# A change to a kernel

A Trainium2 kernel in raw Bass. Each change is traced through the code before it is run; then its result is given, and at the end why.

## The inputs

From the reference program:

~~~python
kernel_name = 'mk_vit_tower_d1_tok_img512_r4_fbbe28'
~~~

The reference program's inputs, by name, type and shape:

~~~text
x: float32 [8, 1, 128, 128]
L0_tok_W1_w: float32 [128, 256]
L0_tok_W1_b: float32 [128]
L0_tok_W1_sw: float32 [128, 256]
L0_tok_W1_sb: float32 [128]
L0_tok_W2_w: float32 [128, 256]
L0_tok_W2_b: float32 [128]
L0_tok_W2_sw: float32 [128, 256]
L0_tok_W2_sb: float32 [128]
L0_tok_W3_w: float32 [128, 128]
L0_tok_W3_b: float32 [128]
L0_tok_eps_in1: float32 [256]
L0_tok_eps_out1: float32 [128]
L0_tok_eps_in2: float32 [256]
L0_tok_eps_out2: float32 [128]
L0_attn_Wqkv: float32 [384, 128]
L0_attn_bqkv: float32 [384]
L0_attn_Wproj: float32 [128, 128]
L0_attn_bproj: float32 [128]
L0_ffn_ln_g: float32 [128]
L0_ffn_ln_b: float32 [128]
L0_ffn_wg_group: float32 [128, 4]
L0_ffn_wg_inner: float32 [4, 128, 8]
L0_ffn_W1: float32 [4, 8, 128, 512]
L0_ffn_b1: float32 [4, 8, 512]
L0_ffn_W2: float32 [4, 8, 512, 128]
L0_ffn_b2: float32 [4, 8, 128]
L0_ffn_gln_g: float32 [4, 128]
L0_ffn_gln_b: float32 [4, 128]
~~~

## The kernel

This version passes the check below. Parts that the changes do not touch are left out, as marked.

~~~python
from contextlib import ExitStack
import numpy as np
import concourse.bass as bass
from concourse import mybir
F32 = mybir.dt.float32
F16 = mybir.dt.float16
ALU = mybir.AluOpType
ACT = mybir.ActivationFunctionType
AX = mybir.AxisListType
P = 128
IMG, PIX, PATCH = 8, 128, 16
SIDE = PIX // PATCH
L = SIDE * SIDE
N = IMG * L
NC = N // P
FEAT = PATCH * PATCH
KF = FEAT // P
D = 128
HEADS = 8
HD = D // HEADS
G, E, H = 4, 8, 512
HC = H // P
SETS = G + 1
EPS = 1e-5
TINY = 2.0 ** -60
WCOLS = HC + 2 * H
WSPLIT = 4
AHEAD = 2
STEPS = E * HC
LAG = 6
OUT_LAG = 2
RING = 8
ACT_HIGH = (0, 2)
BACK_STEP = 9
Y_ROOT_STEP = 18
# ... lines 36 to 41 stand in the diff
        where[name] = slice(at, at + width)
        at += width
# ... lines 44 to 50 stand in the diff
TOK_AT, TOK_W = columns(TOK_PARTS)
MID_AT, MID_W = columns(MID_PARTS)
FFN_AT, FFN_W = columns(FFN_PARTS)
def vit_tower(nc, tok_in, x_in, mid_in, ffn_in, experts, out):
    ctx = ExitStack()
    with ctx:
        def sb(name, shape, dt=F32):
            return ctx.enter_context(nc.sbuf_tensor(name, shape, dt))
        def sem(name):
            return ctx.enter_context(nc.semaphore(name))
        bank = [ctx.enter_context(nc.psum_tensor(f"bank{i}", [P, 512], F32)) for i in range(8)]
# ... lines 62 to 65 left out
        ffn = sb("ffn", [P, FFN_W])
        def tk(name):
            return tok[:, TOK_AT[name]]
        def md(name):
            return mid[:, MID_AT[name]]
        def ff(name):
            return ffn[:, FFN_AT[name]]
# ... lines 73 to 81 left out
        gate_u = sb("gate_u", [P, N])
        gate_n = sb("gate_n", [P, N])
        gate_d = sb("gate_d", [P, N])
        gate_r = sb("gate_r", [P, N])
        gated = sb("gated", [P, N])
        pe_b3 = sb("pe_b3", [P, D])
        h0 = sb("h0", [P, NC, D])
        h0_bproj = sb("h0_bproj", [P, NC, D])
        stats = sb("stats", [P, NC, 6])
        mv = sb("mv", [P, NC, 2])
        small = sb("small", [P, 8, NC])
        xhat = sb("xhat", [P, NC, D])
        xhatT = sb("xhatT", [P, N])
        rot_a = sb("rot_a", [P, 2, N])
        rot_b = sb("rot_b", [P, 2, N])
        qkT = sb("qkT", [P, 2, N])
# ... lines 98 to 109 stand in the diff
        zhat = sb("zhat", [P, NC, D])
        inpT = sb("inpT", [P, N])
        zT = sb("zT", [P, N])
        z_hi = sb("z_hi", [P, N], F16)
        z_lo = sb("z_lo", [P, N], F16)
# ... lines 115 to 122 left out
        gatesT = sb("gatesT", [SETS * E, N])
        out_acc = sb("out_acc", [P, NC, D])
        w_stage = sb("w_stage", [P, E, WCOLS])
        w_hi = sb("w_hi", [P, WSPLIT, 2 * H], F16)
        w_lo = sb("w_lo", [P, WSPLIT, 2 * H], F16)
# ... lines 128 to 142 stand in the diff
        iw_landed = [sem(f"iw_landed{i}") for i in range(E)]
        gates_stored, out_stored = sem("gates_stored"), sem("out_stored")
        dve_chain, act_chain, pool_chain = sem("dve_chain"), sem("act_chain"), sem("pool_chain")
        noise_ready, noise_root = sem("noise_ready"), sem("noise_root")
        weights_noisy = sem("weights_noisy")
        gate_mm, inner_mm = sem("gate_mm"), sem("inner_mm")
        cap_ready, u_ready = sem("cap_ready"), sem("u_ready")
        denom_ready, denom_inverse = sem("denom_ready"), sem("denom_inverse")
        gated_ready, h0_mm, h0_ready = sem("gated_ready"), sem("h0_mm"), sem("h0_ready")
        h0b_ready = sem("h0b_ready")
        var_ready, root_ready = sem("var_ready"), sem("root_ready")
        xhat_ready, xhatT_mm, xhatT_ready = sem("xhat_ready"), sem("xhatT_mm"), sem("xhatT_ready")
        qk_mm, v_mm = sem("qk_mm"), sem("v_mm")
# ... lines 156 to 163 stand in the diff
        inp_ready, inpT_mm, inpT_ready = sem("inp_ready"), sem("inpT_mm"), sem("inpT_ready")
        zhat_ready, zT_mm, zT_ready = sem("zhat_ready"), sem("zT_mm"), sem("zT_ready")
        z_hi_ready, z_lo_ready = sem("z_hi_ready"), sem("z_lo_ready")
        logits_mm, gap_ready, gap_exp = sem("logits_mm"), sem("gap_ready"), sem("gap_exp")
        gates_ready, gatesT_mm, gatesT_ready = sem("gates_ready"), sem("gatesT_mm"), sem("gatesT_ready")
        b2_mm, moe_seeded, seed_out_mm = sem("b2_mm"), sem("moe_seeded"), sem("seed_out_mm")
        w_hi_ready, w_lo_ready = sem("w_hi_ready"), sem("w_lo_ready")
        up_done, relu_done = sem("up_done"), sem("relu_done")
        act_hi_done = sem("act_hi_done")
# ... lines 173 to 179 stand in the diff
        def wide(ap, shape):
            return ap.to_broadcast(shape)
        def reuse(eng, signal, count):
            if not isinstance(count, int) or count > 0:
                eng.wait_ge(signal, count)
        @block.sync
        def _(sync):
# ... lines 187 to 190 left out
            sync.dma_start(ffn[:], ffn_in).then_inc(ffn_landed, 16)
# ... lines 192 to 194 left out
            sync.dma_start(gates_dram[:, :], gatesT[0:G * E, :]).then_inc(gates_stored, 16)
            sync.wait_ge(gates_stored, 16)
            for e in range(E):
                sync.dma_start(iw_rows[:, e, :], gates_dram[e:e + 1, :].to_broadcast([P, N])).then_inc(iw_landed[e], 16)
            with sync.Fori(1, G) as g:
                for e in range(E):
                    expert = sync.snap(g * E + e)
                    through, biased = sync.snap(g * E + (e + 1 - E)), sync.snap(g * STEPS + (HC * (e + 1) - STEPS))
                    sync.wait_ge(relu_done, biased)
                    sync.sem_inc(held, 1)
                    sync.dma_start(w_stage[:, e, :], experts[bass.ds(expert, 1), :, :].squeeze(0)).then_inc(w_landed[e], 16)
                    sync.wait_ge(o_gated_ready, through)
                    sync.sem_inc(held, 1)
                    sync.dma_start(iw_rows[:, e, :], gates_dram[bass.ds(expert, 1), :].to_broadcast([P, N])).then_inc(iw_landed[e], 16)
            for e in range(AHEAD):
# ... lines 210 to 218 stand in the diff
            pe.wait_ge(weights_noisy, 1)
            wn = w_noisy[:].rearrange("p (k w h) -> p k w h", k=KF, w=2)
            for w, done in ((0, gate_mm), (1, inner_mm)):
                for k in range(KF):
                    mm = nc.tensor.matmul(bank[w][:], wn[:, k, w, :], patches[:, k, :], start=(k == 0), stop=(k == KF - 1))
                mm.then_inc(done, 1)
            pe.wait_ge(mid_landed, 16)
            pe.wait_ge(gated_ready, 1)
            for c in range(NC):
                mm = nc.tensor.matmul(bank[2][:, c * P:(c + 1) * P], gated[:, c * P:(c + 1) * P], md("w3T"), start=True, stop=True)
            mm.then_inc(h0_mm, 1)
            for c in range(NC):
                pe.wait_ge(xhat_ready, c + 1)
                mm = nc.tensor.transpose(bank[3][:, c * P:(c + 1) * P], xhat[:, c, :], ident)
            mm.then_inc(xhatT_mm, 1)
            pe.wait_ge(xhatT_ready, 1)
            for i in range(4):
                w = mid[:, MID_AT["wqkvT"].start + i * D:MID_AT["wqkvT"].start + (i + 1) * D]
                nc.tensor.matmul(bank[4 + i][:], w, xhatT[:], start=True, stop=True).then_inc(qk_mm, 1)
# ... lines 238 to 245 stand in the diff
            pe.wait_ge(k_heads_dve, DVE_HEADS)
            pe.wait_ge(k_heads_act, HEADS - DVE_HEADS)
            pe.wait_ge(h0_ready, 1)
            for c in range(NC):
                for half in range(2):
                    b = 2 * c + half
                    mm = nc.tensor.matmul(bank[2 + c][half * L:(half + 1) * L, :], qkT[:, 0, b * L:(b + 1) * L],
                                          k_heads[:, b].rearrange("p h k -> p (h k)"), start=True, stop=True)
                mm.then_inc(scores_mm, 1)
# ... lines 255 to 277 stand in the diff
            mm.then_inc(zT_mm, 1)
            for c in range(NC):
                pe.wait_ge(inp_ready, c + 1)
                mm = nc.tensor.transpose(bank[4][:, c * P:(c + 1) * P], inp[:, c, :], ident)
            mm.then_inc(inpT_mm, 1)
            pe.wait_ge(ffn_landed, 16)
            pe.wait_ge(inpT_ready, 1)
            for c in range(NC):
                nc.tensor.matmul(bank[6][:, c * G:(c + 1) * G], inpT[:, c * P:(c + 1) * P], ff("wg"), start=True, stop=True)
            pe.wait_ge(zT_ready, 1)
            for c in range(NC):
                mm = nc.tensor.matmul(bank[6][:, 128 + c * G * E:128 + (c + 1) * G * E], zT[:, c * P:(c + 1) * P], ff("wgi"), start=True, stop=True)
            mm.then_inc(logits_mm, 1)
            def up(g, s):
# ... lines 292 to 296 left out
                cols = slice(c * P, (c + 1) * P)
                nc.tensor.matmul(bank[c][:], w_hi[:, e % WSPLIT, cols], z_hi[:], start=True, stop=False)
                nc.tensor.matmul(bank[c][:], w_hi[:, e % WSPLIT, cols], z_lo[:], start=False, stop=False)
                nc.tensor.matmul(bank[c][:], w_lo[:, e % WSPLIT, cols], z_hi[:], start=False, stop=True).then_inc(up_done, 1)
            def down(g, s):
                e, c = divmod(s, HC)
                pe.wait_ge(split_done, g * STEPS + (s + 1))
                if c == 0:
                    reuse(pe, o_gated_ready, g * E + (e - 1))
                cols = slice(H + c * D, H + (c + 1) * D)
                o = bank[4 + e % 2]
                nc.tensor.matmul(o[:], w_hi[:, e % WSPLIT, cols], h_hi[:, e % 2, c, :], start=(c == 0), stop=False)
                nc.tensor.matmul(o[:], w_hi[:, e % WSPLIT, cols], h_lo[:, e % 2, c, :], start=False, stop=False)
                nc.tensor.matmul(o[:], w_lo[:, e % WSPLIT, cols], h_hi[:, e % 2, c, :], start=False, stop=(c == HC - 1)).then_inc(down_done, 1)
# ... lines 311 to 319 stand in the diff
                    mm = nc.tensor.transpose(bank[7][0:SETS * E, c * P:(c + 1) * P], gates[:, c].rearrange("p s e -> p (s e)"), ident)
                mm.then_inc(gatesT_mm, 1)
            def moe_bias(g):
                pe.wait_ge(gatesT_ready, 1)
                if g >= 2:
                    pe.wait_ge(moe_seeded, g - 1)
                b2 = ffn[0:SETS * E, FFN_AT["b2"].start + g * D:FFN_AT["b2"].start + (g + 1) * D]
                nc.tensor.matmul(bank[6 + g % 2][:], b2, gatesT[:], start=True, stop=True).then_inc(b2_mm, 1)
            def out_bias():
                pe.wait_ge(moe_seeded, G)
                for c in range(NC):
                    mm = nc.tensor.matmul(bank[7][:, c * P:(c + 1) * P], gatesT[:, c * P:(c + 1) * P],
                                          ffn[0:SETS * E, FFN_AT["gln_b"]], start=True, stop=True)
                mm.then_inc(seed_out_mm, 1)
            def group(g):
                for s in range(STEPS):
                    if isinstance(g, int):
# ... lines 337 to 346 left out
                        if s == SEED_STEP + 4 * G:
                            out_bias()
                    else:
                        up(g, s)
                        down(g, s - LAG)
                        if s == BACK_STEP:
                            back(g)
            group(0)
            with pe.Fori(1, G) as g:
# ... lines 356 to 362 stand in the diff
            def link(ins):
                chain[0] += 1
                ins.then_inc(act_chain, 1)
                act.wait_ge(act_chain, chain[0])
            def root(src, tmp, dst, ready):
                link(nc.scalar.activation(tmp, src, ACT.Ln))
                nc.scalar.activation(dst, tmp, ACT.Exp, scale=-0.5).then_inc(ready, 1)
            def split_hi(e):
                nc.scalar.activation(w_hi[:, e % WSPLIT, :], w_stage[:, e, HC:], ACT.Copy).then_inc(w_hi_ready, 1)
# ... lines 372 to 375 left out
            nc.scalar.activation(gate_u[:], gate_cap[:], ACT.Exp).then_inc(u_ready, 1)
            act.wait_ge(denom_ready, 1)
            link(nc.scalar.activation(gate_cap[:], gate_d[:], ACT.Ln))
            nc.scalar.activation(gate_r[:], gate_cap[:], ACT.Exp, scale=-1.0).then_inc(denom_inverse, 1)
# ... lines 380 to 382 left out
            act.wait_ge(var_ready, 1)
            root(small[:, 0, :], small[:, 1, :], small[:, 2, :], root_ready)
            act.wait_ge(xhatT_mm, 1)
            nc.scalar.activation(xhatT[:], bank[3][:], ACT.Copy).then_inc(xhatT_ready, 1)
            act.wait_ge(k_ready, 1)
# ... lines 388 to 401 stand in the diff
            for c in range(NC):
                nc.scalar.activation(inp[:, c, :], h1[:, c, :], ACT.Identity, scale=small[:, 6, c:c + 1], bias=small[:, 2, c:c + 1]).then_inc(inp_ready, 1)
            act.wait_ge(inpT_mm, 1)
            nc.scalar.activation(inpT[:], bank[4][:], ACT.Copy).then_inc(inpT_ready, 1)
            act.wait_ge(zT_ready, 1)
            nc.scalar.activation(z_hi[:], zT[:], ACT.Copy).then_inc(z_hi_ready, 1)
            act.wait_ge(gap_ready, 1)
            nc.scalar.activation(top[:, 5, :], top[:, 4, :], ACT.Exp).then_inc(gap_exp, 1)
            def y_root(g):
# ... lines 411 to 413 left out
                nc.scalar.activation(y_small[:, 1, :], y_small[:, 0, :], ACT.Ln).then_inc(y_root_ready, 1)
                act.wait_ge(y_root_ready, 2 * g - 1)
                nc.scalar.activation(y_small[:, 2, :], y_small[:, 1, :], ACT.Exp, scale=-0.5).then_inc(y_root_ready, 1)
            def group(g):
                for s in range(STEPS):
                    e, c = divmod(s, HC)
                    if isinstance(g, int) and s == LAG + 1:
                        act.wait_ge(gatesT_mm, 1)
                        nc.scalar.activation(gatesT[:], bank[7][0:SETS * E, :], ACT.Copy).then_inc(gatesT_ready, 1)
# ... lines 423 to 427 left out
                    act.wait_ge(up_done, g * STEPS + (s + 1))
                    reuse(act, split_done, g * STEPS + (s + 1 - RING))
                    nc.scalar.activation(relu[:, s % RING, :], bank[c][:], ACT.Relu, bias=w_stage[:, e, c:c + 1]).then_inc(relu_done, 1)
                    if c in ACT_HIGH:
                        reuse(act, down_done, g * STEPS + (s + 1 - 2 * HC))
                        act.wait_ge(relu_done, g * STEPS + (s + 1))
                        nc.scalar.activation(h_hi[:, e % 2, c, :], relu[:, s % RING, :], ACT.Copy).then_inc(act_hi_done, 1)
# ... lines 435 to 439 left out
            y_root(G)
        @block.gpsimd
        def _(pool):
            def split_lo(e):
                nc.gpsimd.tensor_tensor(w_lo[:, e % WSPLIT, :], w_stage[:, e, HC:], w_hi[:, e % WSPLIT, :], ALU.subtract).then_inc(w_lo_ready, 1)
            for e in range(AHEAD):
                pool.wait_ge(w_hi_ready, e + 1)
                split_lo(e)
            pool.wait_ge(mid_landed, 16)
            pool.wait_ge(h0_ready, 1)
# ... lines 450 to 460 stand in the diff
            nc.gpsimd.tensor_tensor(out_acc[:], h1[:], inp[:], ALU.add).then_inc(out_seeded, 1)
            def sum_output(g, e):
                if isinstance(g, int):
                    g, e = g + e // E, e % E
                if isinstance(g, int) and g == 0 and e in (0, E - 1):
                    pool.wait_ge(moe_seeded, G if e else 1)
                pool.wait_ge(o_gated_ready, g * E + (e + 1))
                if not (isinstance(g, int) and g == 0 and e == 0):
                    pool.wait_ge(o_summed, g * E + e)
                if isinstance(g, int):
                    acc = moeT[:, g, :]
                else:
                    acc = moeT[:, bass.ds(g + e // E, 1), :].rearrange("p a n -> p (a n)")
                pool.sem_inc(held, 1)
                nc.gpsimd.tensor_tensor(moe_sumT[:] if e % E == E - 1 else acc, acc, o_gated[:, e % 2, :], ALU.add).then_inc(o_summed, 1)
            def group(g):
                for e in range(E):
                    if not isinstance(g, int) or e >= OUT_LAG:
                        sum_output(g, e - OUT_LAG)
                    pool.wait_ge(w_hi_ready, g * E + (e + AHEAD + 1))
                    split_lo((e + AHEAD) % E)
# ... lines 482 to 488 stand in the diff
            chain = [0]
            def link(ins):
                chain[0] += 1
                ins.then_inc(dve_chain, 1)
                dve.wait_ge(dve_chain, chain[0])
            def newton(ve, y, t, out_):
# ... lines 495 to 504 stand in the diff
                nc.vector.tensor_scalar(small[:, 0, :], mv[:, :, 1], EPS, None, ALU.add).then_inc(var_ready, 1)
            dve.wait_ge(tok_landed, 16)
            link(nc.vector.scalar_tensor_tensor(noise_abs[:], tok[:, 0:NOISE], -1.0, tok[:, 0:NOISE], ALU.mult, ALU.max))
            nc.vector.tensor_scalar(noise_abs[:], noise_abs[:], TINY, None, ALU.max).then_inc(noise_ready, 1)
            dve.wait_ge(noise_root, 1)
            link(nc.vector.tensor_tensor(noise_f[:], tok[:, 0:NOISE], noise_log[:], ALU.mult))
# ... lines 511 to 513 left out
            nc.vector.tensor_tensor(b_noisy[:], tk("sb"), f_out, ALU.mult).then_inc(dve_chain, 1)
# ... lines 515 to 518 left out
            for i in range(KF * 2):
                cols = slice(i * D, (i + 1) * D)
                ins = nc.vector.scalar_tensor_tensor(w_noisy[:, cols], w_noise[:, cols], f_in[:, i:i + 1], tk("w")[:, cols], ALU.mult, ALU.add)
            ins.then_inc(weights_noisy, 1)
# ... lines 523 to 525 left out
            nc.vector.tensor_scalar(gate_cap[:], bank[0][:], b_noisy[:, 0:1], 20.0, ALU.add, ALU.min).then_inc(cap_ready, 1)
            link(nc.vector.tensor_scalar(gate_in[:], bank[0][:], b_noisy[:, 0:1], None, ALU.add))
            dve.wait_ge(u_ready, 1)
            link(nc.vector.scalar_tensor_tensor(gate_n[:], gate_u[:], 2.0, gate_u[:], ALU.add, ALU.mult))
            nc.vector.tensor_scalar(gate_d[:], gate_n[:], 2.0, None, ALU.add).then_inc(denom_ready, 1)
            dve.wait_ge(inner_mm, 1)
            link(nc.vector.scalar_tensor_tensor(gate_in[:], bank[1][:], b_noisy[:, 1:2], gate_in[:], ALU.add, ALU.mult))
            link(nc.vector.tensor_tensor(gate_n[:], gate_n[:], gate_in[:], ALU.mult))
            dve.wait_ge(denom_inverse, 1)
            nc.vector.tensor_tensor(gated[:], gate_n[:], gate_r[:], ALU.mult).then_inc(gated_ready, 1)
# ... lines 536 to 542 stand in the diff
                nc.vector.tensor_scalar(xhat[:, c, :], h0[:, c, :], mv[:, c, 0:1], small[:, 6, c:c + 1], ALU.subtract, ALU.mult).then_inc(xhat_ready, 1)
            for n, (i, name, table) in enumerate([(0, "q", "cos"), (0, "qs", "sin"), (1, "k", "cos"), (1, "ks", "sin")]):
                src = {"q": 0, "qs": 1, "k": 2, "ks": 3}[name]
                dst = rot_a if table == "cos" else rot_b
                dve.wait_ge(qk_mm, src + 1)
                turned = (nc.vector.scalar_tensor_tensor(dst[:, i, :].rearrange("p (b l) -> p b l", b=IMG), bank[4 + src][:].rearrange("p (b l) -> p b l", b=IMG),
                                                    mid[:, MID_AT["bqkv"].start + src:MID_AT["bqkv"].start + src + 1],
                                                    md(table).unsqueeze(1).to_broadcast([P, IMG, L]), ALU.add, ALU.mult))
# ... lines 551 to 555 left out
                else:
                    link(turned)
                    nc.vector.tensor_tensor(qkT[:, i, :], rot_a[:, i, :], rot_b[:, i, :], ALU.add).then_inc(k_ready, 1)
                    dve.wait_ge(k_ready, 1)
                    for h in range(DVE_HEADS):
                        nc.vector.tensor_scalar(k_heads[:, :, h, :], qkT[:, 1, :].rearrange("p (b l) -> p b l", b=IMG),
                                                mid[:, MID_AT["headmask"].start + h:MID_AT["headmask"].start + h + 1], None, ALU.mult).then_inc(k_heads_dve, 1)
            for i in range(2):
# ... lines 564 to 600 stand in the diff
            flat = lambda t: t[:].rearrange("p c s e -> p (c s) e")
            spread = lambda ap: ap.unsqueeze(2).to_broadcast([P, NC * SETS, E])
            order = ff("order").unsqueeze(1).to_broadcast([P, NC * SETS, E])
            chain[0] += 2
            nc.vector.memset(logits[:, :, G, G:E], -1e30).then_inc(dve_chain, 1)
            dve.wait_ge(logits_mm, 1)
            nc.vector.tensor_copy(logits[:, :, G, 0:G], bank[6][:, 0:NC * G].rearrange("p (c g) -> p c g", c=NC)).then_inc(dve_chain, 1)
            link(nc.vector.tensor_copy(logits[:].rearrange("p c s e -> p c (s e)")[:, :, 0:G * E],
                                       bank[6][:, 128:128 + NC * G * E].rearrange("p (c x) -> p c x", c=NC)))
# ... lines 610 to 616 left out
            nc.vector.tensor_tensor(top[:, 4, :], top[:, 2, :], top[:, 0, :], ALU.subtract).then_inc(gap_ready, 1)
# ... lines 618 to 627 left out
            nc.vector.tensor_tensor(flat(gates), flat(first), flat(second), ALU.add).then_inc(gates_ready, 1)
            def seed(g):
                dve.wait_ge(b2_mm, g + 1)
                nc.vector.tensor_tensor(moeT[:, g, :], bank[6 + g % 2][:], zT[:], ALU.add).then_inc(moe_seeded, 1)
# ... lines 632 to 635 left out
            def high(g, s):
                e, c = divmod(s, HC)
                dve.wait_ge(relu_done, g * STEPS + (s + 1))
                reuse(dve, down_done, g * STEPS + (s + 1 - 2 * HC))
                nc.vector.tensor_copy(h_hi[:, e % 2, c, :], relu[:, s % RING, :]).then_inc(hi_done, 1)
            def low(g, s):
                e, c = divmod(s, HC)
                own = HC - len(ACT_HIGH)
                if c in ACT_HIGH:
                    dve.wait_ge(act_hi_done, g * (E * len(ACT_HIGH)) + (e * len(ACT_HIGH) + sorted(ACT_HIGH).index(c) + 1))
# ... lines 646 to 669 stand in the diff
                    for c in range(NC):
                        ins = nc.vector.bn_aggr(y_mv[:, c, :], y_stats[:, c, :])
# ... lines 672 to 699 stand in the diff
                        high(g, s)
                    low(g, s)
                    if isinstance(g, int):
                        if s in SEED_AT:
# ... lines 704 to 706 left out
                    if s % HC == 2 and (s >= 2 * HC or not isinstance(g, int)):
                        gate_output(g, s // HC - 2)
                    if not isinstance(g, int) and s in Y_AT:
                        y_out(g, Y_AT[s])
            group(0)
# ... lines 712 to 718 stand in the diff
def shape_tables():
    pos = np.arange(L, dtype=np.float32)[:, None]
    div = np.exp(np.arange(0, D, 2, dtype=np.float32) * np.float32(-np.log(10000.0) / D)).astype(np.float32)
    ang = (pos * div).astype(np.float32)
    pe = np.stack([np.sin(ang), np.cos(ang)], axis=-1).reshape(L, D).astype(np.float32)
    freqs = (1.0 / np.float32(10000.0) ** (np.arange(0, HD, 2, dtype=np.float32) / HD)).astype(np.float32)
    turn = np.outer(np.arange(L, dtype=np.float32), freqs).astype(np.float32)
    dim = np.arange(D) % HD
    cos = np.cos(turn)[:, dim // 2].T.astype(np.float32)
# ... lines 728 to 730 left out
    parmask = (p[:, None] // L == (np.arange(D)[None, :] // HD) % 2).astype(np.float32)
# ... lines 732 to 734 left out
def kernel(**inputs):
# ... lines 736 to 739 left out
    def rows(v):
        return np.broadcast_to(v.reshape(1, -1), (P, v.size))
    def pack(parts, values):
        return np.ascontiguousarray(np.concatenate([values[n].reshape(P, w) for n, w in parts], axis=1))
# ... lines 744 to 746 left out
    tok = {
        "noise_in": np.stack([a["L0_tok_eps_in1"], a["L0_tok_eps_in2"]]).reshape(2, KF, P).transpose(2, 1, 0),
        "noise_out": np.stack([a["L0_tok_eps_out1"], a["L0_tok_eps_out2"]], axis=1),
        "noise_row": rows(np.stack([a["L0_tok_eps_out1"], a["L0_tok_eps_out2"]])),
        "b": np.stack([a["L0_tok_W1_b"], a["L0_tok_W2_b"]], axis=1),
        "sb": np.stack([a["L0_tok_W1_sb"], a["L0_tok_W2_sb"]], axis=1),
        "w": feat(a["L0_tok_W1_w"], a["L0_tok_W2_w"]),
        "sw": feat(a["L0_tok_W1_sw"], a["L0_tok_W2_sw"]),
    }
    swap = np.arange(D) ^ 1
    wq, wk, wv = a["L0_attn_Wqkv"].reshape(3, D, D)
    bq, bk, bv = a["L0_attn_bqkv"].reshape(3, D)
# ... lines 759 to 765 stand in the diff
    b2 = np.zeros((P, G, D), np.float32)
    for g in range(G):
        b2[g * E:(g + 1) * E, g] = a["L0_ffn_b2"][g]
    gln_b = np.zeros((P, D), np.float32)
    gln_b[G * E:G * E + G] = a["L0_ffn_gln_b"]
    ffn = {
        "wg": a["L0_ffn_wg_group"], "wgi": a["L0_ffn_wg_inner"].transpose(1, 0, 2), "ln_g": a["L0_ffn_ln_g"],
        "ln_b": a["L0_ffn_ln_b"], "order": t["order"], "gln_g": rows(a["L0_ffn_gln_g"]), "gln_b": gln_b, "b2": b2,
# ... lines 774 to 786 left out
~~~

## The check

Each version is built for the chip and then run in the instruction-level simulator with its race detector on. The run must end, and the outputs must be finite and agree with the reference within bounds. A version can fail by a data race, a semaphore race, a deadlock, NaN or inf, wrong values, a read of memory that it has not written, or a refusal by the build. The simulator fills memory that was never written with NaN and refuses most reads of bytes that still belong to an earlier tile.

## Change 1, to the kernel above

~~~diff
--- before.py
+++ after.py
@@ -36,6 +36,7 @@
 DVE_HEADS = 5
 SEED_STEP = LAG + 2
 PT_BANK = [6, 7, 0, 1]
+ATTN_BANK, SUM_BANK = [2, 4], [3, 5]
 def columns(parts):
     at, where = 0, {}
     for name, width in parts:
@@ -44,7 +45,7 @@
     return where, at
 TOK_PARTS = [("noise_in", KF * 2), ("noise_out", 2), ("noise_row", 2 * D), ("b", 2), ("sb", 2), ("w", KF * 2 * D),
              ("sw", KF * 2 * D)]
-MID_PARTS = [("w3T", D), ("b3", D), ("pe", D), ("ident", D), ("wqkvT", 5 * D), ("bqkv", 4), ("bv", 1),
+MID_PARTS = [("w3T", D), ("b3", D), ("pe", D), ("ident", D), ("wqkvT", 5 * D), ("bqkv", 4), ("bv_row", D), ("ones", L),
              ("cos", L), ("sin", L), ("headmask", HEADS), ("parmask", D), ("wprojT", D), ("bproj", D)]
 FFN_PARTS = [("wg", G), ("wgi", G * E), ("ln_g", 1), ("ln_b", 1), ("order", E), ("gln_g", G * D), ("gln_b", D),
              ("b2", G * D)]
@@ -98,12 +99,11 @@
         k_heads = sb("k_heads", [P, IMG, HEADS, L])
         v_heads = sb("v_heads", [P, IMG, D])
         row_max = sb("row_max", [P, NC, HEADS])
-        row_sum = sb("row_sum", [P, NC, HEADS])
-        row_inv = sb("row_inv", [P, NC, HEADS])
         shifted = sb("shifted", [P, NC, HEADS * L])
         probs_both = sb("probs_both", [P, 2, NC, HEADS * L])
         probs, probsT = probs_both[:, 0], probs_both[:, 1]
-        probs_n = sb("probs_n", [P, NC, HEADS * L])
+        h_lo_store = sb("h_lo_store", [P, NC, N])
+        sum_log, sum_inv = gate_u, gate_r
         attnT = sb("attnT", [P, N])
         h1 = sb("h1", [P, NC, D])
         inp = sb("inp", [P, NC, D])
@@ -128,15 +128,14 @@
         iw_rows = k_heads[:].rearrange("p b h k -> p (b h k)").rearrange("p (e n) -> p e n", e=E)
         relu = probs_both[:].rearrange("p t c n -> p (t c) n")
         h_hi = shifted[:].rearrange("p c n -> p (c n)").bitcast(F16).rearrange("p (t c n) -> p t c n", t=2, c=HC)
-        h_lo = probs_n[:].rearrange("p c n -> p (c n)").bitcast(F16).rearrange("p (t c n) -> p t c n", t=2, c=HC)
+        h_lo = h_lo_store[:].rearrange("p c n -> p (c n)").bitcast(F16).rearrange("p (t c n) -> p t c n", t=2, c=HC)
         o_gated = sb("o_gated", [P, 2, N])
         moeT = sb("moeT", [P, G, N])
         moe_sumT = sb("moe_sumT", [P, N])
         y_stats = sb("y_stats", [P, NC, 6])
         y_mv = sb("y_mv", [P, NC, 2])
         y_small = sb("y_small", [P, 6, NC])
-        y_hat = sb("y_hat", [P, NC, D])
-        y_scaled = sb("y_scaled", [P, NC, D])
+        y_gain = sb("y_gain", [P, NC, D])
         x_landed = sem("x_landed")
         tok_landed, mid_landed, ffn_landed = sem("tok_landed"), sem("mid_landed"), sem("ffn_landed")
         w_landed = [sem(f"w_landed{i}") for i in range(E)]
@@ -156,8 +155,7 @@
         rot_ready, q_ready, k_ready = sem("rot_ready"), sem("q_ready"), sem("k_ready")
         k_heads_dve, k_heads_act, v_ready = sem("k_heads_dve"), sem("k_heads_act"), sem("v_ready")
         scores_mm, shifted_ready, probs_ready = sem("scores_mm"), sem("shifted_ready"), sem("probs_ready")
-        inv_ready, probs_normed = sem("inv_ready"), sem("probs_normed")
-        last_probs_normed = sem("last_probs_normed")
+        sums_mm, sums_inverse = sem("sums_mm"), sem("sums_inverse")
         probsT_mm, probsT_ready = sem("probsT_mm"), sem("probsT_ready")
         attn_mm, attn_ready, proj_mm = sem("attn_mm"), sem("attn_ready"), sem("proj_mm")
         shift_ready, out_seeded = sem("shift_ready"), sem("out_seeded")
@@ -173,7 +171,7 @@
         hi_done, split_done, down_done = sem("hi_done"), sem("split_done"), sem("down_done")
         o_gated_ready, o_summed = sem("o_gated_ready"), sem("o_summed")
         yT_mm, y_var_ready, y_root_ready, yT_read = sem("yT_mm"), sem("y_var_ready"), sem("y_root_ready"), sem("yT_read")
-        out_ready = sem("out_ready")
+        out_ready, last_gated = sem("out_ready"), sem("last_gated")
         held = sem("held")
         ident = md("ident")
         block = ctx.enter_context(nc.Block())
@@ -210,9 +208,10 @@
                 sync.wait_ge(w_lo_ready, (G - 1) * E + e + 1)
                 sync.wait_ge(relu_done, (G - 1) * STEPS + HC * (e + 1))
                 sync.dma_start(w_stage[:, e, 0:HC], experts[e, :, 0:HC]).then_inc(w_landed[e], 16)
-            sync.wait_ge(out_ready, 1)
-            sync.dma_start(out.rearrange("(c p) d -> p c d", p=P), out_acc[:]).then_inc(out_stored, 16)
-            sync.wait_ge(out_stored, 16)
+            for half in range(2):
+                sync.wait_ge(out_ready, 2 * half + 2)
+                sync.dma_start(out.rearrange("(c p) d -> p c d", p=P)[:, 2 * half:2 * half + 2], out_acc[:, 2 * half:2 * half + 2]).then_inc(out_stored, 16)
+            sync.wait_ge(out_stored, 32)
         @block.tensor
         def _(pe):
             pe.wait_ge(x_landed, 16)
@@ -238,8 +237,9 @@
             wv = mid[:, MID_AT["wqkvT"].start + 4 * D:MID_AT["wqkvT"].start + 5 * D]
             for b in range(IMG):
                 for half in range(2):
-                    mm = nc.tensor.matmul(bank[b // 4][half * L:(half + 1) * L, (b % 4) * D:(b % 4 + 1) * D],
-                                          xhatT[:, b * L:(b + 1) * L], wv, start=True, stop=True)
+                    v = bank[b // 4][half * L:(half + 1) * L, (b % 4) * D:(b % 4 + 1) * D]
+                    nc.tensor.matmul(v, xhatT[:, b * L:(b + 1) * L], wv, start=True, stop=False)
+                    mm = nc.tensor.matmul(v, md("ones")[0:1], md("bv_row")[0:1], start=False, stop=True)
                 if b % 4 == 3:
                     mm.then_inc(v_mm, 1)
             pe.wait_ge(q_ready, 1)
@@ -255,23 +255,26 @@
             pe.wait_ge(v_ready, 2)
             for c in range(NC + 1):
                 if c < NC:
-                    pe.wait_ge(probs_normed if c < NC - 1 else last_probs_normed, c + 1 if c < NC - 1 else 1)
+                    pe.wait_ge(probs_ready, c + 1)
                     for hp in range(4):
-                        mm = nc.tensor.transpose(bank[PT_BANK[c]][:, hp * P:(hp + 1) * P], probs_n[:, c, hp * P:(hp + 1) * P], ident)
+                        mm = nc.tensor.transpose(bank[PT_BANK[c]][:, hp * P:(hp + 1) * P], probs[:, c, hp * P:(hp + 1) * P], ident)
                     mm.then_inc(probsT_mm, 1)
                 if c >= 1:
                     pe.wait_ge(probsT_ready, c)
+                    for hp in range(4):
+                        mm = nc.tensor.matmul(bank[SUM_BANK[(c - 1) // 2]][hp * 32:(hp + 1) * 32, (c - 1) * P:c * P], md("parmask")[:, hp * 32:(hp + 1) * 32],
+                                              probsT[:, c - 1, hp * P:(hp + 1) * P], start=True, stop=True)
+                    mm.then_inc(sums_mm, 1)
                     for half in range(2):
                         b = 2 * (c - 1) + half
                         for hp in range(4):
-                            mm = nc.tensor.matmul(bank[2][hp * 32:(hp + 1) * 32, b * L:(b + 1) * L],
+                            mm = nc.tensor.matmul(bank[ATTN_BANK[(c - 1) // 2]][hp * 32:(hp + 1) * 32, b * L:(b + 1) * L],
                                                   v_heads[:, b, hp * 32:(hp + 1) * 32],
                                                   probsT[:, c - 1, hp * P + half * L:hp * P + (half + 1) * L], start=True, stop=True)
-            mm.then_inc(attn_mm, 1)
-            pe.wait_ge(attn_ready, 1)
-            for c in range(NC):
-                mm = nc.tensor.matmul(bank[3][:, c * P:(c + 1) * P], attnT[:, c * P:(c + 1) * P], md("wprojT"), start=True, stop=True)
-            mm.then_inc(proj_mm, 1)
+                    mm.then_inc(attn_mm, 1)
+            for c in range(NC):
+                pe.wait_ge(attn_ready, c // 2 + 1)
+                nc.tensor.matmul(bank[SUM_BANK[c // 2]][:, c * P:(c + 1) * P], attnT[:, c * P:(c + 1) * P], md("wprojT"), start=True, stop=True).then_inc(proj_mm, 1)
             for c in range(NC):
                 pe.wait_ge(zhat_ready, c + 1)
                 mm = nc.tensor.transpose(bank[5][:, c * P:(c + 1) * P], zhat[:, c, :], ident)
@@ -311,9 +314,15 @@
             def back(g):
                 pe.wait_ge(o_summed, g * E)
                 for c in range(NC):
-                    mm = nc.tensor.transpose(bank[6][:, c * P:(c + 1) * P],
-                                             moe_sumT[:, c * P:(c + 1) * P], ident)
-                mm.then_inc(yT_mm, 1)
+                    nc.tensor.transpose(bank[6][:, c * P:(c + 1) * P], moe_sumT[:, c * P:(c + 1) * P], ident).then_inc(yT_mm, 1)
+            def back_last():
+                pe.wait_ge(o_summed, G * E - 1)
+                for c in range(NC):
+                    nc.tensor.matmul(bank[c][:, 0:P], moeT[:, G - 1, c * P:(c + 1) * P], ident, start=True, stop=False)
+                for c in range(NC):
+                    pe.wait_ge(last_gated, c + 1)
+                    nc.tensor.matmul(bank[c][:, 0:P], o_gated[:, (E - 1) % 2, c * P:(c + 1) * P], ident,
+                                     start=False, stop=True).then_inc(yT_mm, 1)
             def gates_turn():
                 pe.wait_ge(gates_ready, 1)
                 for c in range(NC):
@@ -356,7 +365,7 @@
                 group(g)
             for s in range(-LAG, 0):
                 down(G, s)
-            back(G)
+            back_last()
         @block.scalar
         def _(act):
             chain = [0]
@@ -388,14 +397,22 @@
             for h in range(DVE_HEADS, HEADS):
                 nc.scalar.activation(k_heads[:, :, h, :], qkT[:, 1, :].rearrange("p (b l) -> p b l", b=IMG), ACT.Copy,
                                      scale=mid[:, MID_AT["headmask"].start + h:MID_AT["headmask"].start + h + 1]).then_inc(k_heads_act, 1)
+            def turned_out(c):
+                act.wait_ge(probsT_mm, c + 1)
+                nc.scalar.activation(probsT[:, c, :], bank[PT_BANK[c]][:], ACT.Copy).then_inc(probsT_ready, 1)
+            def inverse_sums(half):
+                cols = slice(half * N // 2, (half + 1) * N // 2)
+                act.wait_ge(sums_mm, 2 * half + 2)
+                link(nc.scalar.activation(sum_log[:, cols], bank[SUM_BANK[half]][:, cols], ACT.Ln))
+                nc.scalar.activation(sum_inv[:, cols], sum_log[:, cols], ACT.Exp, scale=-1.0).then_inc(sums_inverse, 1)
             for c in range(NC):
                 act.wait_ge(shifted_ready, c + 1)
                 nc.scalar.activation(probs[:, c, :], shifted[:, c, :], ACT.Exp, scale=float(HD) ** -0.5).then_inc(probs_ready, 1)
-                for t in {2: (0,), 3: (1, 2, 3)}.get(c, ()):
-                    act.wait_ge(probsT_mm, t + 1)
-                    nc.scalar.activation(probsT[:, t, :], bank[PT_BANK[t]][:], ACT.Copy).then_inc(probsT_ready, 1)
-            act.wait_ge(attn_mm, 1)
-            nc.scalar.activation(attnT[:], bank[2][:], ACT.Identity, bias=md("bv")).then_inc(attn_ready, 1)
+                if c >= 1:
+                    turned_out(c - 1)
+            turned_out(NC - 1)
+            inverse_sums(0)
+            inverse_sums(1)
             act.wait_ge(var_ready, 3)
             root(small[:, 0:2, :], small[:, 2:4, :], small[:, 4:6, :], root_ready)
             act.wait_ge(shift_ready, 1)
@@ -450,11 +467,6 @@
             nc.gpsimd.tensor_tensor(h0_bproj[:], h0[:], md("bproj").unsqueeze(1).to_broadcast([P, NC, D]), ALU.add).then_inc(h0b_ready, 1)
             pool.wait_ge(rot_ready, 2)
             nc.gpsimd.tensor_tensor(qkT[:, 0, :], rot_a[:, 0, :], rot_b[:, 0, :], ALU.add).then_inc(q_ready, 1)
-            for c in range(NC - 1):
-                pool.wait_ge(inv_ready, c + 1)
-                nc.gpsimd.tensor_tensor(probs_n[:, c, :].rearrange("p (h k) -> p h k", h=HEADS),
-                                        probs[:, c, :].rearrange("p (h k) -> p h k", h=HEADS),
-                                        wide(row_inv[:, c, :].unsqueeze(2), [P, HEADS, L]), ALU.mult).then_inc(probs_normed, 1)
             pool.wait_ge(z_hi_ready, 1)
             nc.gpsimd.tensor_tensor(z_lo[:], zT[:], z_hi[:], ALU.subtract).then_inc(z_lo_ready, 1)
             pool.wait_ge(inp_ready, NC)
@@ -482,7 +494,7 @@
             group(0)
             with pool.Fori(1, G) as g:
                 group(g)
-            for e in range(-OUT_LAG, 0):
+            for e in range(-OUT_LAG, -1):
                 sum_output(G, e)
         @block.vector
         def _(dve):
@@ -495,10 +507,7 @@
                 link(nc.vector.scalar_tensor_tensor(t, y, -0.5, y, ALU.mult, ALU.mult))
                 link(nc.vector.tensor_tensor(t, t, ve, ALU.mult))
                 link(nc.vector.scalar_tensor_tensor(out_, t, 1.5, y, ALU.add, ALU.mult))
-            def token_stats(src):
-                for c in range(NC):
-                    ins = nc.vector.bn_stats(stats[:, c, :], src[:, c, :])
-                link(ins)
+            def variance():
                 for c in range(NC):
                     ins = nc.vector.bn_aggr(mv[:, c, :], stats[:, c, :])
                 link(ins)
@@ -536,7 +545,10 @@
             dve.wait_ge(h0_mm, 1)
             nc.vector.tensor_tensor(h0[:], bank[2][:].rearrange("p (c d) -> p c d", c=NC), pe_b3[:].unsqueeze(1).to_broadcast([P, NC, D]), ALU.add).then_inc(h0_ready, 1)
             dve.wait_ge(h0_ready, 1)
-            token_stats(h0)
+            for c in range(NC):
+                ins = nc.vector.bn_stats(stats[:, c, :], h0[:, c, :])
+            link(ins)
+            variance()
             dve.wait_ge(root_ready, 1)
             newton(small[:, 0, :], small[:, 2, :], small[:, 3, :], small[:, 6, :])
             for c in range(NC):
@@ -564,37 +576,34 @@
                 dve.wait_ge(v_mm, i + 1)
                 nc.vector.tensor_tensor(v_heads[:, 4 * i:4 * i + 4, :], bank[i][:].rearrange("p (b d) -> p b d", b=4),
                                         md("parmask").unsqueeze(1).to_broadcast([P, 4, D]), ALU.mult).then_inc(v_ready, 1)
-            def soft_sum(c):
-                dve.wait_ge(probs_ready, c + 1)
-                link(nc.vector.tensor_reduce(row_sum[:, c, :], probs[:, c, :].rearrange("p (h k) -> p h k", h=HEADS), AX.X, ALU.add))
-                nc.vector.reciprocal(row_inv[:, c, :], row_sum[:, c, :]).then_inc(inv_ready, 1)
             for c in range(NC):
                 dve.wait_ge(scores_mm, c + 1)
                 s3 = bank[2 + c][:].rearrange("p (h k) -> p h k", h=HEADS)
                 link(nc.vector.tensor_reduce(row_max[:, c, :], s3, AX.X, ALU.max))
                 nc.vector.tensor_tensor(shifted[:, c, :].rearrange("p (h k) -> p h k", h=HEADS), s3,
                                         wide(row_max[:, c, :].unsqueeze(2), [P, HEADS, L]), ALU.subtract).then_inc(shifted_ready, 1)
-                if c >= 1:
-                    soft_sum(c - 1)
-            soft_sum(NC - 1)
-            dve.wait_ge(inv_ready, NC)
-            nc.vector.tensor_tensor(probs_n[:, NC - 1, :].rearrange("p (h k) -> p h k", h=HEADS),
-                                    probs[:, NC - 1, :].rearrange("p (h k) -> p h k", h=HEADS),
-                                    wide(row_inv[:, NC - 1, :].unsqueeze(2), [P, HEADS, L]), ALU.mult).then_inc(last_probs_normed, 1)
-            dve.wait_ge(proj_mm, 1)
+            for half in range(2):
+                cols = slice(half * N // 2, (half + 1) * N // 2)
+                dve.wait_ge(attn_mm, 2 * half + 2)
+                dve.wait_ge(sums_inverse, half + 1)
+                nc.vector.tensor_tensor(attnT[:, cols], bank[ATTN_BANK[half]][:, cols], sum_inv[:, cols], ALU.mult).then_inc(attn_ready, 1)
             dve.wait_ge(h0b_ready, 1)
-            link(nc.vector.tensor_tensor(h1[:], bank[3][:].rearrange("p (c d) -> p c d", c=NC), h0_bproj[:], ALU.add))
-            token_stats(h1)
-            dve.wait_ge(var_ready, 2)
-            link(nc.vector.reciprocal(small[:, 7, :], small[:, 0, :]))
-            link(nc.vector.tensor_tensor(small[:, 7, :], small[:, 7, :], mv[:, :, 1], ALU.mult))
-            nc.vector.tensor_scalar(small[:, 1, :], small[:, 7, :], EPS, None, ALU.add).then_inc(var_ready, 1)
+            for half in range(2):
+                cs = slice(2 * half, 2 * half + 2)
+                dve.wait_ge(proj_mm, 2 * half + 2)
+                link(nc.vector.tensor_tensor(h1[:, cs], bank[SUM_BANK[half]][:].rearrange("p (c d) -> p c d", c=NC)[:, cs], h0_bproj[:, cs], ALU.add))
+                for c in range(2 * half, 2 * half + 2):
+                    ins = nc.vector.bn_stats(stats[:, c, :], h1[:, c, :])
+            link(ins)
+            variance()
+            nc.vector.tensor_scalar(small[:, 1, :], mv[:, :, 1], 1.0 + EPS, EPS * EPS, ALU.mult, ALU.add).then_inc(var_ready, 1)
             dve.wait_ge(root_ready, 2)
+            dve.wait_ge(var_ready, 3)
             newton(small[:, 0:2, :], small[:, 4:6, :], small[:, 2:4, :], small[:, 6:8, :])
-            nc.vector.scalar_tensor_tensor(small[:, 2, :], mv[:, :, 0], -1.0, small[:, 6, :], ALU.mult, ALU.mult).then_inc(shift_ready, 1)
-            link(nc.vector.tensor_tensor(small[:, 3, :], small[:, 6, :], small[:, 7, :], ALU.mult))
-            for c in range(NC):
-                nc.vector.tensor_scalar(zhat[:, c, :], h1[:, c, :], mv[:, c, 0:1], small[:, 3, c:c + 1], ALU.subtract, ALU.mult).then_inc(zhat_ready, 1)
+            for c in range(NC):
+                nc.vector.tensor_scalar(zhat[:, c, :], h1[:, c, :], mv[:, c, 0:1], small[:, 7, c:c + 1], ALU.subtract, ALU.mult).then_inc(zhat_ready, 1)
+                if c == 0:
+                    nc.vector.scalar_tensor_tensor(small[:, 2, :], mv[:, :, 0], -1.0, small[:, 6, :], ALU.mult, ALU.mult).then_inc(shift_ready, 1)
             dve.wait_ge(ffn_landed, 16)
             dve.wait_ge(zT_mm, 1)
             nc.vector.tensor_scalar(zT[:], bank[5][:], ff("ln_g"), ff("ln_b"), ALU.mult, ALU.add).then_inc(zT_ready, 1)
@@ -646,24 +655,32 @@
                 else:
                     dve.wait_ge(hi_done, g * (E * own) + (e * own + [x for x in range(HC) if x not in ACT_HIGH].index(c) + 1))
                 nc.vector.tensor_tensor(h_lo[:, e % 2, c, :], relu[:, s % RING, :], h_hi[:, e % 2, c, :], ALU.subtract).then_inc(split_done, 1)
+            def gate_last():
+                dve.wait_ge(down_done, G * STEPS)
+                dve.wait_ge(iw_landed[E - 1], G * 16)
+                dve.wait_ge(o_summed, G * E - 2)
+                for c in range(NC):
+                    cols = slice(c * P, (c + 1) * P)
+                    nc.vector.tensor_tensor(o_gated[:, (E - 1) % 2, cols], bank[4 + (E - 1) % 2][:, cols], iw_rows[:, E - 1, cols], ALU.mult).then_inc(last_gated, 1)
             def gate_output(g, e):
                 dve.wait_ge(down_done, g * STEPS + HC * (e + 1))
                 dve.wait_ge(iw_landed[e % E], g * 16 + (16 if e >= 0 else 0))
                 reuse(dve, o_summed, g * E + (e - 1))
                 nc.vector.tensor_tensor(o_gated[:, e % 2, :], bank[4 + e % 2][:], iw_rows[:, e % E, :], ALU.mult).then_inc(o_gated_ready, 1)
-            y3 = bank[6][:].rearrange("p (c d) -> p c d", c=NC)
-            YLINKS = 9
-            Y_PARTS = 6
-            Y_AT = {12: 0, 16: 1, 20: 2, 24: 3, 28: 4, 30: 5}
+            def y_chunk(g, c):
+                return bank[c][:, 0:P] if isinstance(g, int) else bank[6][:, c * P:(c + 1) * P]
+            YLINKS = 8
+            Y_PARTS = 5
+            Y_AT = {12: 0, 16: 1, 20: 2, 24: 3, 28: 4}
             SEED_AT = {8: 0, 12: 1, 16: 2, 20: 3}
             def y_link(ins, g, n):
                 ins.then_inc(yT_read, 1)
                 dve.wait_ge(yT_read, g * YLINKS + (n + 1 - YLINKS))
             def y_out(g, part):
                 if part == 0:
-                    dve.wait_ge(yT_mm, g)
                     for c in range(NC):
-                        ins = nc.vector.bn_stats(y_stats[:, c, :], y3[:, c, :])
+                        dve.wait_ge(yT_mm, (g - 1) * NC + (c + 1) if isinstance(g, int) else g * NC)
+                        ins = nc.vector.bn_stats(y_stats[:, c, :], y_chunk(g, c))
                     y_link(ins, g, 0)
                 if part == 1:
                     dve.sem_inc(held, 1)
@@ -672,28 +689,30 @@
                     y_link(ins, g, 1)
                     nc.vector.tensor_scalar(y_small[:, 0, :], y_mv[:, :, 1], EPS, None, ALU.add).then_inc(y_var_ready, 1)
                 if part == 2:
+                    for c in range(NC):
+                        if isinstance(g, int):
+                            gain = ffn[:, FFN_AT["gln_g"].start + (g - 1) * D:FFN_AT["gln_g"].start + g * D]
+                        else:
+                            gain = ff("gln_g").rearrange("p (g d) -> p g d", g=G)[:, bass.ds(g - 1, 1), :].rearrange("p a d -> p (a d)")
+                        ins = nc.vector.scalar_tensor_tensor(y_gain[:, c, :], y_chunk(g, c), y_mv[:, c, 0:1], gain, ALU.subtract, ALU.mult)
+                    y_link(ins, g, 2)
+                if part == 3:
                     dve.wait_ge(y_root_ready, 2 * g)
                     y = y_small[:, 2, :]
-                    y_link(nc.vector.scalar_tensor_tensor(y_small[:, 3, :], y, -0.5, y, ALU.mult, ALU.mult), g, 2)
-                    y_link(nc.vector.tensor_tensor(y_small[:, 3, :], y_small[:, 3, :], y_small[:, 0, :], ALU.mult), g, 3)
-                    y_link(nc.vector.scalar_tensor_tensor(y_small[:, 4, :], y_small[:, 3, :], 1.5, y, ALU.add, ALU.mult), g, 4)
+                    y_link(nc.vector.scalar_tensor_tensor(y_small[:, 3, :], y, -0.5, y, ALU.mult, ALU.mult), g, 3)
+                    y_link(nc.vector.tensor_tensor(y_small[:, 3, :], y_small[:, 3, :], y_small[:, 0, :], ALU.mult), g, 4)
+                    y_link(nc.vector.scalar_tensor_tensor(y_small[:, 4, :], y_small[:, 3, :], 1.5, y, ALU.add, ALU.mult), g, 5)
                     if isinstance(g, int):
                         gw = gates[:, :, G, g - 1]
                     else:
                         gw = gates[:, :, G, bass.ds(g - 1, 1)].rearrange("p c a -> p (c a)")
-                    y_link(nc.vector.tensor_tensor(y_small[:, 5, :], y_small[:, 4, :], gw, ALU.mult), g, 5)
-                if part == 3:
+                    y_link(nc.vector.tensor_tensor(y_small[:, 5, :], y_small[:, 4, :], gw, ALU.mult), g, 6)
+                if part == 4:
                     for c in range(NC):
-                        ins = nc.vector.tensor_scalar(y_hat[:, c, :], y3[:, c, :], y_mv[:, c, 0:1], y_small[:, 5, c:c + 1], ALU.subtract, ALU.mult)
-                    y_link(ins, g, 6)
-                if part == 4:
-                    if isinstance(g, int):
-                        gain = ffn[:, FFN_AT["gln_g"].start + (g - 1) * D:FFN_AT["gln_g"].start + g * D].unsqueeze(1)
-                    else:
-                        gain = ff("gln_g").rearrange("p (g d) -> p g d", g=G)[:, bass.ds(g - 1, 1), :]
-                    y_link(nc.vector.tensor_tensor(y_scaled[:], y_hat[:], gain.to_broadcast([P, NC, D]), ALU.mult), g, 7)
-                if part == 5:
-                    y_link(nc.vector.tensor_tensor(out_acc[:], out_acc[:], y_scaled[:], ALU.add), g, 8)
+                        ins = nc.vector.scalar_tensor_tensor(out_acc[:, c, :], y_gain[:, c, :], y_small[:, 5, c:c + 1], out_acc[:, c, :], ALU.mult, ALU.add)
+                        if isinstance(g, int) and c < NC - 1:
+                            ins.then_inc(out_ready, 1)
+                    y_link(ins, g, 7)
             def group(g):
                 for s in range(STEPS):
                     if s % HC not in ACT_HIGH:
@@ -712,7 +731,7 @@
             with dve.Fori(1, G) as g:
                 group(g)
             gate_output(G, -2)
-            gate_output(G, -1)
+            gate_last()
             for part in range(Y_PARTS):
                 y_out(G, part)
             nc.vector.engine_nop().then_inc(out_ready, 1)
@@ -759,7 +778,7 @@
     mid = {
         "w3T": a["L0_tok_W3_w"].T, "b3": rows(a["L0_tok_W3_b"]), "pe": t["pe"], "ident": t["ident"],
         "wqkvT": np.concatenate([wq.T, wq[swap].T, wk.T, wk[swap].T, wv.T], axis=1),
-        "bqkv": np.stack([bq, bq[swap], bk, bk[swap]], axis=1), "bv": bv,
+        "bqkv": np.stack([bq, bq[swap], bk, bk[swap]], axis=1), "bv_row": rows(bv), "ones": np.ones((P, L), np.float32),
         "cos": t["cos"], "sin": t["sin"], "headmask": t["headmask"], "parmask": t["parmask"],
         "wprojT": a["L0_attn_Wproj"].T, "bproj": rows(a["L0_attn_bproj"]),
     }
~~~

### Trace

1. The diff in order.
- `ATTN_BANK=[2,4]` and `SUM_BANK=[3,5]` are new. `bv` becomes `bv_row` (128 columns) plus `ones` (64).
- `row_sum`, `row_inv`, `probs_n`, `y_hat` and `y_scaled` go. `h_lo_store` and `y_gain` come, and `sum_log`, `sum_inv` alias `gate_u`, `gate_r`.
- Semaphores: `sums_mm`, `sums_inverse`, `last_gated` replace three old ones.
- The output DMA is split in two. PE gets a V bias matmul, sums matmuls, split attention and projection, and `back_last`.
- ACT gets `turned_out` and `inverse_sums`. Pool loses normalisation and the last sum.
- DVE gets split attention, h1 and statistics, new variance algebra, `gate_last`, and y in five parts.

2. Space and shapes. `mid` grows by 128+64-1=191 columns, 764 bytes. `y_hat` and `y_scaled` (4096 bytes) become one 2048-byte tensor and 256 bytes of row sums go, so the total shrinks. `h_lo_store` is 4x512 fp32, 8192 bytes, which as F16 is 4096 = 2x4x512. It fits the view.

3. V bias. Does `start=False` add to the right data? The first matmul writes v with `start=True`, and the next, K=1, names the same columns and partitions. The Trainium skill's PSUM page says a start clears bits over bank and quadrants, then sets those it writes; the second therefore adds. Later b values clear bits of finished groups only. `ones[0:1]` is [1,64], `bv_row[0:1]` is [1,128], output [64,128]. Both are packed into `mid`, landed before. Normalising sum(p*(v+bv)) by sum(p) gives attention plus bv, as before.

4. Sums values. A transposed block hp has partition (head parity, key) and free query. `parmask[:, hp*32:(hp+1)*32]` selects the parity of each output feature, so each of 32 rows holds its head's sum at column (c-1)*128+query. Attention writes b*64+l, the same column. The product with `sum_inv` lines up.

5. Do sums or attention overwrite live scores in banks 2 to 5? First trip, c=1: PE waits `probsT_ready` 1. ACT issues `turned_out(0)` only after `shifted_ready` 2, so DVE has read banks 2 and 3. Index 2 (banks 4, 5) needs `probsT_ready` 3, made after `shifted_ready` 4. Both pairs are free.

6. Cycle between PE and ACT? PE transposes 0 and 1 (`probs_ready` 2), then needs `turned_out(0)`, which follows exp 1. Trip c=2 needs exp 2, issued after `turned_out(0)`. Trip c=3 needs exp 3, after `turned_out(1)`, whose `probsT_mm` 2 exists. Trip c=4 needs `turned_out(3)`, whose `probsT_mm` 4 came in trip 3. Everything advances.

7. Inverse and projection. `inverse_sums(0)` reads bank 3 after `sums_mm` 2; half 1 reads bank 5 after 4. DVE waits `attn_mm` 2 or 4 and `sums_inverse` 1 or 2. Projection c=0,1 writes bank 3 after `attn_ready` 1, hence after ACT's read; c=2,3 writes bank 5 after 2. DVE reads them at `proj_mm` 2 and 4. While ACT reads bank 5, PE writes 4 or 3. No bank is shared at once. The old `gate_u` and `gate_r` readers precede `gated_ready`, upstream of every sum.

8. Removed waits. DVE no longer waits `probs_ready`, yet later overwrites `shifted` as `h_hi`. It waited `sums_inverse`, which ACT makes after all exps, and ACT is strict FIFO. The ring over `probsT` is written by ACT after `var_ready` 3, downstream of `attn_mm` 4.

9. h1 and variance. Each half links the h1 write before its `bn_stats`; the last is linked before `bn_aggr`. Old product: (v+e)(v/(v+e)+e) = v(1+e)+e^2, exactly the new `small[:,1]`. Its inverse root is `small[:,7]`, used in zhat. `var_ready` reaches 1, 2, 3 and DVE waits 3 and `root_ready` 2 before `newton`, whose last op is linked. `small[:,2]` is rewritten after that and covered by `shift_ready`. ACT's reads are covered.

10. Loop y. `y_link` indices are 0, 1, 2, 3 to 6, 7: eight, and `YLINKS` is 8; g=1,n=0 waits 1, g=3,n=7 waits 24. `yT_mm` is 4 per back, and the loop waits g*4. Part 3 at step 24 needs the root that ACT makes at step 18 from part 1 at 16. Does `back(g+1)` overwrite bank 6 early? It waits for all eight sums of group g, whose last gate follows part 2 on DVE. `y_gain` is linked before part 4 reads it, and part 4 is linked before the next part 2. The algebra (y-mean)*gain*factor+out is unchanged.

11. Tail sums. Pool's single call has group 3, e=6, writes `moeT[:,3]` and brings `o_summed` to 31. `back_last` waits 31. `gate_last` waits `down_done` 128, `iw_landed[7]` 64 (16+3*16) and `o_summed` 30, the last reader of `o_gated[:,1]`. All are reachable: of `down_done`, `gate_output(G,-2)` needs only 124. Nobody printed waits for `o_gated_ready` 32.

12. Are banks 0 to 3 free for `back_last`? The last `down` waits `split_done` 128, after every relu read its bank. Four open groups sit in four banks, so no start clears another's bits. The second operand is `o_gated`, guarded by `last_gated` c+1. DVE waits `yT_mm` 13 to 16 chunk by chunk; PE is then in a different bank. Bank 5 is read only by DVE.

13. Output. `out_ready` gets three increments for chunks 0 to 2, and the nop, behind the wait on `yT_read` 32, gives 4. The first DMA waits 2 and reads chunks 0,1 while DVE writes 2,3; the second waits 4. The shared `out_stored` is waited only at 32, the total of both DMAs, so no partial count is used.

14. Unprinted: the first wait for `out_seeded` on DVE and the output seed. Part 4 still runs in group 1 or later. Nothing printed shows that order altered.

15. Weighing. No fault was found. The riskiest new access is the sums matmul into bank 3, a former score bank; it is closed by `turned_out(c - 1)` standing after `act.wait_ge(shifted_ready, c + 1)`. The next is the accumulation in `back_last`, closed by separate banks and `last_gated`. A pass is expected, the residue being builder rules on the K=1 matmul and unseen lines.

Verdict before the run: it passes the check (chance of passing: 84 in 100).

### Result

The version passed the check.

## Why change 1 passed

A near version failed with a data race:

~~~text
PsumBankConflict: PSUM bank conflict (core 0): Activation READ(bank3) and the earlier PE WRITE(bank3) both use PSUM bank 3, partitions 0-31, and nothing orders them: the earlier instruction is PE instruction #97 and engine Activation is only synchronized with PE instructions through #96.
Prior Instruction I-370 :  PE Matmult wait:S[probsT_ready]>=3 out=[dt.float32@bank3_set+256:[[512, 32], [1, 128]]] in=[dt.float32@probs_both_set+3072:[[4096, 128], [1, 128]], dt.float32@mid_set+1484:[[1868, 128], [1, 32]]] start_tensor_calc=True stop_tensor_calc=True tile_size=(128, 32) tile_position=(0, 0) 
[cut]
~~~

From that version to this one (the hunks that bear on the fault; 7 others are left out):

~~~diff
--- before.py
+++ after.py
@@ -37,4 +37,5 @@
 SEED_STEP = LAG + 2
 PT_BANK = [6, 7, 0, 1]
+ATTN_BANK, SUM_BANK = [2, 4], [3, 5]
 def columns(parts):
     at, where = 0, {}
@@ -262,5 +263,5 @@
                     pe.wait_ge(probsT_ready, c)
                     for hp in range(4):
-                        mm = nc.tensor.matmul(bank[3][hp * 32:(hp + 1) * 32, (c - 1) * P:c * P], md("parmask")[:, hp * 32:(hp + 1) * 32],
+                        mm = nc.tensor.matmul(bank[SUM_BANK[(c - 1) // 2]][hp * 32:(hp + 1) * 32, (c - 1) * P:c * P], md("parmask")[:, hp * 32:(hp + 1) * 32],
                                               probsT[:, c - 1, hp * P:(hp + 1) * P], start=True, stop=True)
                     mm.then_inc(sums_mm, 1)
@@ -268,5 +269,5 @@
                         b = 2 * (c - 1) + half
                         for hp in range(4):
-                            mm = nc.tensor.matmul(bank[2][hp * 32:(hp + 1) * 32, b * L:(b + 1) * L],
+                            mm = nc.tensor.matmul(bank[ATTN_BANK[(c - 1) // 2]][hp * 32:(hp + 1) * 32, b * L:(b + 1) * L],
                                                   v_heads[:, b, hp * 32:(hp + 1) * 32],
                                                   probsT[:, c - 1, hp * P + half * L:hp * P + (half + 1) * L], start=True, stop=True)
@@ -404,5 +404,5 @@
                 cols = slice(half * N // 2, (half + 1) * N // 2)
                 act.wait_ge(sums_mm, 2 * half + 2)
-                link(nc.scalar.activation(sum_log[:, cols], bank[3][:, cols], ACT.Ln))
+                link(nc.scalar.activation(sum_log[:, cols], bank[SUM_BANK[half]][:, cols], ACT.Ln))
                 nc.scalar.activation(sum_inv[:, cols], sum_log[:, cols], ACT.Exp, scale=-1.0).then_inc(sums_inverse, 1)
             for c in range(NC):
@@ -587,9 +587,14 @@
                 dve.wait_ge(attn_mm, 2 * half + 2)
                 dve.wait_ge(sums_inverse, half + 1)
-                nc.vector.tensor_tensor(attnT[:, cols], bank[2][:, cols], sum_inv[:, cols], ALU.mult).then_inc(attn_ready, 1)
-            dve.wait_ge(proj_mm, 1)
+                nc.vector.tensor_tensor(attnT[:, cols], bank[ATTN_BANK[half]][:, cols], sum_inv[:, cols], ALU.mult).then_inc(attn_ready, 1)
             dve.wait_ge(h0b_ready, 1)
-            link(nc.vector.tensor_tensor(h1[:], bank[4][:].rearrange("p (c d) -> p c d", c=NC), h0_bproj[:], ALU.add))
-            token_stats(h1)
+            for half in range(2):
+                cs = slice(2 * half, 2 * half + 2)
+                dve.wait_ge(proj_mm, 2 * half + 2)
+                link(nc.vector.tensor_tensor(h1[:, cs], bank[SUM_BANK[half]][:].rearrange("p (c d) -> p c d", c=NC)[:, cs], h0_bproj[:, cs], ALU.add))
+                for c in range(2 * half, 2 * half + 2):
+                    ins = nc.vector.bn_stats(stats[:, c, :], h1[:, c, :])
+            link(ins)
+            variance()
             nc.vector.tensor_scalar(small[:, 1, :], mv[:, :, 1], 1.0 + EPS, EPS * EPS, ALU.mult, ALU.add).then_inc(var_ready, 1)
             dve.wait_ge(root_ready, 2)
~~~

The sum matmuls and their reader overlap by design. ACT reads half 0 after `act.wait_ge(sums_mm, 2 * half + 2)`, a count of 2, while PE still has the sums for c=3 and c=4 to write.

`turned_out(NC - 1)` before `inverse_sums(0)` does not help. It waits for `probsT_mm` 4, which PE raises in trip c=3 before that trip's sum matmuls.

`ATTN_BANK, SUM_BANK = [2, 4], [3, 5]` pairs with `bank[SUM_BANK[(c - 1) // 2]]`: c=1,2 write bank 3 and c=3,4 write bank 5. ACT reads `bank[SUM_BANK[half]]`, so bank 3 has no pending sum write at count 2, and bank 5 has none at 4. Projection returns to bank 3 only after `attn_ready` 1, behind `sums_inverse` 1.

The near version kept every sum in `bank[3]`. Its message names the c=3 write: `wait:S[probsT_ready]>=3` and offset 256, which is (3-1)*128, against an Activation read of bank 3. ACT reads columns 0 to 255, so the bytes differ; the message's rule is about bank and partitions. The PSUM page agrees: disjoint columns of one bank and quadrant still collide.

The attention product has the same form: DVE reads bank 2 at `attn_mm` 2 while later trips write bank 4. With all of it in `bank[2]`, as in the near version, a like conflict is likely; that version's message reports only bank 3.

On a chip. No chip run of this version is shown, and a pass in the simulator leaves that open.

The trace in hindsight. The forecast was right. Step 7 decided it: "No bank is shared at once" is true. It says what PE writes meanwhile only for ACT's read of bank 5; for the read of bank 3, the pair in the message, it gives the counts but not PE's trips c=3 and c=4 in banks 5 and 4. Step 15 ranks the old score bank as the riskiest access, closed by `turned_out(c - 1)`; that line holds, but the near run failed on the reader overlap instead. Step 14 rested on left-out lines for the seed of `out_acc`. The pass settles step 15's doubt about builder rules on the K=1 bias matmul, for the build and simulator only.

To carry over. When a reader on another engine is let in at a partial count, check which bank the producer writes next. In PSUM, disjoint columns of one bank and quadrant do not separate two engines; each half needs its own bank or quadrant, or an order between the read and the later writes.
